# A change to a kernel

A Trainium2 kernel in raw Bass for eight cores. Each change is traced through the code before it is run; then its result is given, and at the end why.

## The inputs

From the reference program:

~~~python
kernel_name = 'mk_seq_preln_d2_jaxref_1024_8b3606'
~~~

The reference program's inputs, by name, type and shape, before any split over the cores:

~~~text
L0_attn_x: float32 [8, 2048, 1024]
L0_attn_Wq: float32 [1024, 1024]
L0_attn_bq: float32 [1024]
L0_attn_Wk: float32 [1024, 1024]
L0_attn_bk: float32 [1024]
L0_attn_Wv: float32 [1024, 1024]
L0_attn_bv: float32 [1024]
L0_attn_Wo: float32 [1024, 1024]
L0_attn_bo: float32 [1024]
L0_attn_decay_params: float32 [16, 2]
L0_attn_mix_weights: float32 [16, 2]
L0_ffn_weight: float32 [1024, 1024]
L0_ffn_bias: float32 [1024]
L1_attn_Wq: float32 [1024, 1024]
L1_attn_bq: float32 [1024]
L1_attn_Wk: float32 [1024, 1024]
L1_attn_bk: float32 [1024]
L1_attn_Wv: float32 [1024, 1024]
L1_attn_bv: float32 [1024]
L1_attn_Wo: float32 [1024, 1024]
L1_attn_bo: float32 [1024]
L1_attn_ln_gamma: float32 [1024]
L1_attn_ln_beta: float32 [1024]
L1_ffn_w_gate: float32 [2816, 1024]
L1_ffn_w_up: float32 [2816, 1024]
L1_ffn_w_down: float32 [1024, 2816]
~~~

## The kernel

This version passes the check below. Parts that the changes do not touch are left out, as marked.

~~~python
import numpy as np
import ml_dtypes
from contextlib import ExitStack
import concourse.bass as bass
import concourse.mybir as mybir
from concourse.bass_utils import run_bass_kernel_spmd
F32 = mybir.dt.float32
BF16 = mybir.dt.bfloat16
F16 = mybir.dt.float16
AF = mybir.ActivationFunctionType
ALU = mybir.AluOpType
AX = mybir.AxisListType
# ... lines 13 to 15 left out
NT = T // 128
# ... lines 17 to 24 left out
class Space:
    def __init__(self, nc, prefix, at):
        self.nc, self.prefix, self.at = nc, prefix, at
    def __call__(self, name, shape, dtype):
        size = int(np.prod(shape[1:])) * mybir.dt.size(dtype)
        t = self.nc.alloc_sbuf_tensor_at(self.prefix + name, shape, dtype, offset=self.at)
        self.at += (size + 31) // 32 * 32
        assert self.at <= SB_END, (self.prefix + name, self.at)
# ... lines 33 to 35 left out
        self.sem = nc.alloc_semaphore(name)
# ... lines 37 to 40 left out
class Common:
    def __init__(self, nc):
# ... lines 43 to 45 left out
        self.lst = sp("lst", [128, NT * 16], F32)
        self.bo = [sp(f"bo{i}", [1, D], BF16) for i in range(2)]
        sp.at = SB_LOW + 8192
# ... lines 49 to 52 left out
        self.rest = sp.at
# ... lines 54 to 60 left out
def layer_norm_stats(v, x, lst, c, bn, nbn, mean_var):
    for i in range(2):
        v.bn_stats(lst[:, c + 6 * i:c + 6 * i + 6], x[:, i * 512:(i + 1) * 512]).then_inc(bn, 1)
    v.wait_ge(bn, nbn)
    v.bn_aggr(lst[:, c + 12:c + 14], lst[:, c:c + 12]).then_inc(mean_var, 1)
FP8 = mybir.dt.float8e4
U16 = mybir.dt.uint16
ROUND = float(2 ** 22)
def block_scales(v, dv, xg, bm, nblk, qmax, eps):
    v.wait_ge(dv.sem, dv.n)
    v.tensor_reduce(bm[:, 0:nblk].unsqueeze(2), xg, AX.X, ALU.max,
# ... lines 72 to 74 left out
    v.tensor_scalar(bm[:, nblk:2 * nblk], bm[:, 0:nblk], 1.0 / qmax, eps,
                    ALU.mult, ALU.max).then_inc(dv.sem, dv.up())
    yield
    v.wait_ge(dv.sem, dv.n)
    v.reciprocal(bm[:, 2 * nblk:3 * nblk], bm[:, nblk:2 * nblk]).then_inc(dv.sem, dv.up())
    yield
def quant_fp6(v, dv, x_ap, out_ap, scr, nblk, done, blk=32):
    W = nblk * blk
    bm, q = scr["bm"], scr["q8"]
    xg = x_ap.rearrange("p (n i) -> p n i", i=blk)
    yield from block_scales(v, dv, xg, bm, nblk, 7.5, 1e-30)
    rb = bm[:, 2 * nblk:3 * nblk].unsqueeze(2).broadcast_to([128, nblk, blk])
    scb = bm[:, nblk:2 * nblk].unsqueeze(2).broadcast_to([128, nblk, blk])
    qg = q[:, 0:W].rearrange("p (n i) -> p n i", i=blk)
    v.wait_ge(dv.sem, dv.n)
    v.tensor_scalar_mul(bm[:, 2 * nblk:3 * nblk], bm[:, 2 * nblk:3 * nblk], 2.0 ** -6).then_inc(dv.sem, dv.up())
    yield
    v.tensor_scalar_mul(bm[:, nblk:2 * nblk], bm[:, nblk:2 * nblk], 2.0 ** 6).then_inc(dv.sem, dv.up())
    yield
    v.wait_ge(dv.sem, dv.n)
    v.tensor_tensor(qg, xg, rb, ALU.mult, saturate=False).then_inc(dv.sem, dv.up())
    yield
    v.wait_ge(dv.sem, dv.n)
    v.tensor_tensor(out_ap.rearrange("p (n i) -> p n i", i=blk), qg, scb, ALU.mult).then_inc(done, 1)
    yield
class Prep:
    def __init__(self, nc, nm, at, jobs, slab, quant, blk):
        sb = Space(nc, nm, at)
        self.units = [(w, s, c, s0, ww) for w, s, nch, width, ww in jobs
                      for c in range(nch) for s0 in range(0, width, ww)]
# ... lines 105 to 107 left out
        self.scr["bm"] = sb("bm", [128, 3 * slab // blk], F32)
# ... lines 109 to 143 left out
class Prep4:
    def __init__(self, nc, nm, at, jobs):
        sb = Space(nc, nm, at)
        self.units = [(w, s, c, s0, ww) for w, s, nch, width, ww in jobs
                      for c in range(nch) for s0 in range(0, width, ww)]
# ... lines 149 to 151 left out
        self.bm = [sb(f"bm{i}", [128, 192], F32) for i in range(2)]
# ... lines 153 to 156 left out
        self.step = [nc.alloc_semaphore(f"{nm}lane_steps{i}") for i in range(2)]
# ... lines 158 to 178 left out
    def lane(self, v, lane):
        for u in range(lane, len(self.units), 2):
            ww = self.units[u][4]
            nb, k, sem = ww // 16, 7 * (u // 2), self.step[lane]
            y, q, mag, bm, x = self.y[lane], self.q[lane], self.mag[lane], self.bm[lane], self.wch[u % 4]
# ... lines 184 to 188 left out
            v.tensor_reduce(bm[:, 0:nb].unsqueeze(2), xg, AX.X, ALU.max, apply_absolute_value=True).then_inc(sem, 1)
            yield
            v.wait_ge(sem, k + 1)
            v.tensor_scalar(bm[:, 64:64 + nb], bm[:, 0:nb], 1.0 / 6.0, 1e-12, ALU.mult, ALU.max).then_inc(sem, 1)
            yield
            v.wait_ge(sem, k + 2)
            v.reciprocal(bm[:, 128:128 + nb], bm[:, 64:64 + nb]).then_inc(sem, 1)
            yield
            v.wait_ge(sem, k + 3)
            v.tensor_tensor(yg, xg, bm[:, 128:128 + nb].unsqueeze(2).broadcast_to([128, nb, 16]), ALU.mult).then_inc(sem, 1)
# ... lines 199 to 204 left out
            v.scalar_tensor_tensor(out=y[:, 0:ww], in0=mag[:, 0:ww], scalar=1.5 * ROUND, in1=y[:, 0:ww],
                                   op0=ALU.max, op1=ALU.add).then_inc(sem, 1)
            yield
            v.wait_ge(sem, k + 6)
            v.scalar_tensor_tensor(out=q[:, 0:ww], in0=mag[:, 0:ww], scalar=1.5 * ROUND, in1=y[:, 0:ww],
                                   op0=ALU.max, op1=ALU.subtract).then_inc(sem, 1)
# ... lines 211 to 214 left out
            v.tensor_tensor(self.wqb[u % 4][:, 0:ww].rearrange("p (n i) -> p n i", i=16),
                            q[:, 0:ww].rearrange("p (n i) -> p n i", i=16),
                            bm[:, 64:64 + nb].unsqueeze(2).broadcast_to([128, nb, 16]), ALU.mult).then_inc(self.quantised, 1)
# ... lines 218 to 227 left out
def build_fused():
# ... lines 229 to 233 left out
    def attn_dram(layer, pre):
        d = {}
        for nm, shape in (("wqT", [D, D]), ("wkT", [D, D]), ("wvT", [D, D]),
                          ("woT", [D, D]), ("bq_pc", [128, NC]), ("bk_pc", [128, NC]),
                          ("bv_row", [1, D]), ("bo_row", [1, D])):
            d[nm] = nc.dram_tensor(pre + nm, shape, F32, kind="ExternalInput")
# ... lines 240 to 271 left out
def heads(nc, dv, pre, layer, cm, dram, x_d, prep):
    ctx = ExitStack()
    sb = Space(nc, pre, cm.rest)
    def ps(name, shape, dtype=F32):
        return ctx.enter_context(nc.psum_tensor(pre + name, shape, dtype))
    def sem(name):
        return nc.alloc_semaphore(pre + name)
    LAG = 3 if layer == 0 else 2
    NE, NM = LAG + 2, 3
# ... lines 281 to 285 left out
    if layer == 0:
        lst = sb("lst", [128, 2 * 16], F32)
# ... lines 288 to 293 left out
        xt = [a32[:, i * D:(i + 1) * D] for i in range(2)] + [qkb[j][1].bitcast(F32)[:, 0:D] for j in range(2)]
# ... lines 295 to 297 left out
        assert sb.at <= cm.wo_at
# ... lines 299 to 307 left out
    lnd, rc, at = sem("sums_log"), sem("recip"), sem("attn_written")
    if layer == 0:
        bv_in, wv_in, c_one, eye_in = sem("bv_in"), sem("wv_in"), sem("ones_set"), sem("eye_in")
        x_in = [sem(f"x_in{i}") for i in range(4)]
        bn, mv_s, ln_s, rstd_s, u_s = sem("bn"), sem("mean_var"), sem("ln_var"), sem("rstd"), sem("u_written")
        tr, cp = sem("transposed"), sem("u_fm_copied")
# ... lines 314 to 319 left out
    def gpsimd_heads(g):
# ... lines 321 to 323 left out
        for hp in range(NHP):
# ... lines 325 to 333 left out
            for j, src in enumerate((dram["wqT"], dram["wkT"])):
                g.dma_start(out=wqk[hp % 2][:, j * D:(j + 1) * D].rearrange("p (c f) -> p c f", c=NC),
                            in_=src.ap().rearrange("(c p) f -> p c f", p=128)
# ... lines 337 to 348 left out
    def sync_heads(sp):
        def load_x(t):
            if t >= 4:
                sp.wait_ge(u_s, t - 3)
            sp.dma_start(out=xt[t % 4], in_=x_d.ap()[t * 128:(t + 1) * 128, :]).then_inc(x_in[t % 4], 16)
        if layer == 0:
# ... lines 355 to 359 left out
            sp.dma_start(out=bvb, in_=dram["bv_row"].ap().broadcast_to([128, D])).then_inc(bv_in, 16)
            sp.dma_start(out=dist, in_=cm.dist.ap().broadcast_to([16, NG])).then_inc(dist_in, 16)
# ... lines 362 to 374 left out
    def vector_heads(v):
        def decays():
# ... lines 377 to 380 left out
            v.tensor_scalar(dm[:, 2:4], dm[:, 2:4], dm[:, 4:5], None, ALU.subtract).then_inc(mix_v, 1)
        def mix():
            v.wait_ge(mix_a, 2)
            v.tensor_reduce(dm[:, 5:6], dm[:, 2:4], AX.X, ALU.add).then_inc(mix_v, 1)
            v.wait_ge(mix_v, 4)
            v.reciprocal(dm[:, 6:7], dm[:, 5:6]).then_inc(mix_v, 1)
            v.wait_ge(mix_v, 5)
            v.tensor_scalar(dm[:, 2:4], dm[:, 2:4], dm[:, 6:7], 0.125, ALU.mult, ALU.mult).then_inc(mix_v, 1)
        def table(k):
            cw = min(1024, NG - 1024 * k)
            v.wait_ge(g_a, 2 * k + 2)
            v.tensor_tensor(gtab[:, 1024 * k:1024 * k + cw], gtmp[0][:, 0:cw], gtmp[1][:, 0:cw], ALU.add).then_inc(g_v, 1)
        def stats(t):
            v.wait_ge(x_in[t % 4], 16 * (t // 4 + 1))
            if t >= 2:
                v.wait_ge(u_s, t - 1)
            layer_norm_stats(v, xt[t % 4], lst, (t % 2) * 16, bn, 2 * t + 2, mv_s)
        def normalise(t):
            c0 = (t % 2) * 16
            v.wait_ge(rstd_s, t + 1)
            if t >= 2:
                v.wait_ge(tr, t - 1)
            v.tensor_scalar(ubf[t % 2], xt[t % 4], lst[:, c0 + 12:c0 + 13], lst[:, c0 + 14:c0 + 15],
                            ALU.subtract, ALU.mult).then_inc(u_s, 1)
        def v_copy(t):
# ... lines 406 to 408 left out
            v.tensor_tensor(v_all[:, t * D:(t + 1) * D], psS[t % 2][:], bvb, ALU.add).then_inc(ve, 1)
        if layer == 0:
# ... lines 411 to 413 left out
            stats(0)
            for t in range(NT):
                if t + 1 < NT:
                    stats(t + 1)
# ... lines 418 to 432 left out
        def weigh(b):
            v.wait_ge(rc, b + 1)
            v.tensor_mul(attn[:, (b // 4) * T + (b % 4) * 512:(b // 4) * T + (b % 4 + 1) * 512],
                         pA[b % 2][:], rec[:]).then_inc(at, 1)
        def qk_copy(i):
# ... lines 438 to 441 left out
            v.tensor_scalar(qkb[j][hp % 2][:, ts * 512:(ts + 1) * 512], pqk(i)[:],
                            (bq, bk)[j][:, hp:hp + 1], None, ALU.add).then_inc(qe, 1)
        if layer == 0:
            for g in range(NSTEP):
                hp, qb, kc = g // 64, g // 16 % 4, g % 16
                if g % 64 == 0:
                    v.wait_ge(em_in[hp % 2], 32 * (hp // 2 + 1))
                c0 = (T - 1) + qb * 512 - kc * 128
# ... lines 450 to 456 left out
                v.tensor_tensor(m3, p3, e3, ALU.mult).then_inc(mk, 1)
# ... lines 458 to 474 left out
    def scalar_heads(s):
        def rstd(t):
            c0 = (t % 2) * 16
            s.wait_ge(mv_s, t + 1)
            s.activation(out=lst[:, c0 + 15:c0 + 16], in_=lst[:, c0 + 13:c0 + 14], func=AF.Ln, bias=epsb[:, 0:1]).then_inc(ln_s, 1)
            s.wait_ge(ln_s, t + 1)
            s.activation(out=lst[:, c0 + 14:c0 + 15], in_=lst[:, c0 + 15:c0 + 16], func=AF.Exp,
                         scale=np.float32(-0.5)).then_inc(rstd_s, 1)
        def u_copy(t):
            s.wait_ge(tr, t + 1)
            s.activation(out=u_fm[:].rearrange("p (c w) -> p c w", c=NC)[:, :, t * 128:(t + 1) * 128],
                         in_=ptr[t % 2][:].rearrange("p (c w) -> p c w", c=NC), func=AF.Identity,
                         bias=np.float32(0.0)).then_inc(cp, 1)
        def qk_copy(i):
# ... lines 489 to 492 left out
            s.activation(out=qkb[j][hp % 2][:, ts * 512:(ts + 1) * 512], in_=pqk(i)[:], func=AF.Identity,
                         bias=(bq, bk)[j][:, hp:hp + 1]).then_inc(qe, 1)
        def table(k):
# ... lines 496 to 500 left out
            for n in range(2):
                s.activation(out=gtmp[n][:, 0:cw], in_=dist[:, 1024 * k:1024 * k + cw], func=AF.Exp, scale=dm[:, n:n + 1],
                             bias=dm[:, 2 + n:3 + n]).then_inc(g_a, 1)
        if layer == 0:
            s.wait_ge(c_one, 1)
            rstd(0)
            for t in range(NT):
                if t + 1 < NT:
                    rstd(t + 1)
# ... lines 510 to 524 left out
        def recip(b):
# ... lines 526 to 528 left out
            if b:
                s.wait_ge(at, b)
            s.activation(out=rec[:], in_=lsum[:], func=AF.Exp, scale=np.float32(-1.0)).then_inc(rc, 1)
        for g in range(NSTEP):
# ... lines 533 to 539 left out
            else:
                s.wait_ge(sc, g + 1)
                s.activation(out=ebf[g % NE][:], in_=psS[g % 2][:], func=AF.Exp,
                             scale=np.float32(0.125)).then_inc(ex, 1)
# ... lines 544 to 546 left out
    def tensor_heads(pe):
        def transposes(t):
# ... lines 549 to 555 left out
            inst.then_inc(tr, 1)
# ... lines 557 to 568 left out
        def qk_project(i, c):
            hp, (j, ts) = i // 8, GROUPS[i % 8]
            if c == 0:
# ... lines 572 to 575 left out
                elif i >= 2:
# ... lines 577 to 594 left out
        def scores(g):
            hp, qb, kc = g // 64, g // 16 % 4, g % 16
            qsl, ksl = slice(qb * 512, (qb + 1) * 512), slice(kc * 128, (kc + 1) * 128)
# ... lines 598 to 605 left out
        def weighted(g):
            hp, b, kc = g // 64, g // 16, g % 16
            vb = kc * D + hp * 128
            e, first, last = ebf[g % NE], kc == 0, kc == NT - 1
            pe.wait_ge(ex, g + 1)
            if first and b >= 2:
                pe.wait_ge(at, b - 1)
            pe.matmul(pA[b % 2][0:64, :], v_all[:, vb:vb + 64], e[:, 0:512], start=first, stop=last, tile_position=(0, 0))
            pe.matmul(pA[b % 2][64:128, :], v_all[:, vb + 64:vb + 128], e[:, 512:1024], start=first, stop=last,
# ... lines 615 to 617 left out
            pe.matmul(pB[0:64, :], ones[:, 0:64], e[:, 0:512], start=first, stop=last, tile_position=(0, 0))
            pe.matmul(pB[64:128, :], ones[:, 0:64], e[:, 512:1024], start=first, stop=last,
# ... lines 620 to 635 left out
def rows0(nc, cm, dA, dC, x_d, y_d, stg, fb_d):
    ctx = ExitStack()
    sb = Space(nc, "r0_", cm.rest)
    def ps(name, shape, dtype=F32):
        return ctx.enter_context(nc.psum_tensor("r0_" + name, shape, dtype))
    def sem(name):
        return nc.alloc_semaphore("r0_" + name)
# ... lines 643 to 647 left out
    lstb = cm.lst
    xt = [sb(f"xt{i}", [128, D], F32) for i in range(4)]
    u32 = sb("u32", [128, D], F32)
    q8, bm = sb("q8", [128, D], FP8), sb("bm", [128, 3 * 32], F32)
    xqb, xqT = [sb(f"xqb{i}", [128, D], BF16) for i in range(2)], [sb(f"xqT{i}", [128, D], BF16) for i in range(2)]
    ub = [sb(f"ub{i}", [128, D], BF16) for i in range(3)]
    assert sb.at <= cm.wo_at
# ... lines 655 to 658 left out
    om, oa, bna, mva, rsa, ua = sem("projected"), sem("added"), sem("bn"), sem("mean_var"), sem("rstd"), sem("u")
# ... lines 660 to 664 left out
    def sync_r0(sp):
        def load(t):
            if t >= 4:
                sp.wait_ge(st[t % 4], 16 * (t // 4))
            sp.dma_start(out=xt[t % 4][:], in_=x_d.ap()[t * 128:(t + 1) * 128, :]).then_inc(x_in[t % 4], 16)
# ... lines 670 to 674 left out
        sp.dma_start(out=bvb[:], in_=dC["bv_row"].ap().broadcast_to([128, D])).then_inc(bv_in, 16)
        for t in range(NT):
# ... lines 677 to 679 left out
            sp.dma_start(out=y_d.ap()[t * 128:(t + 1) * 128, :], in_=xt[t % 4][:]).then_inc(st[t % 4], 16)
# ... lines 681 to 684 left out
    def gpsimd_r0(g):
# ... lines 686 to 690 left out
        for hp in range(2):
            for j, src in enumerate((dC["wqT"], dC["wkT"])):
                g.dma_start(out=cm.wqk[hp][:, j * D:(j + 1) * D].rearrange("p (c f) -> p c f", c=NC),
                            in_=src.ap().rearrange("(c p) f -> p c f", p=128)
                            [:, :, hp * 128:(hp + 1) * 128]).then_inc(cm.qk_in[1][hp], 16)
    def vector_r0(v):
        def quant(t):
# ... lines 698 to 702 left out
            v.tensor_reduce(bm[:, 0:32].unsqueeze(2), u3, AX.X, ALU.max, apply_absolute_value=True).then_inc(q.sem, q.up())
            v.wait_ge(q.sem, q.n)
            v.tensor_scalar(bm[:, 32:64], bm[:, 0:32], 2.0 ** 6 / 7.5, 2.0 ** 6 * 1e-30, ALU.mult, ALU.max).then_inc(q.sem, q.up())
            v.wait_ge(q.sem, q.n)
            v.reciprocal(bm[:, 64:96], bm[:, 32:64]).then_inc(q.sem, q.up())
            v.wait_ge(q.sem, q.n)
            v.tensor_tensor(q3, u3, bm[:, 64:96].unsqueeze(2).broadcast_to([128, 32, 32]), ALU.mult,
# ... lines 710 to 713 left out
            v.tensor_tensor(xqb[t % 2][:].rearrange("p (n i) -> p n i", i=32), q3,
                            bm[:, 32:64].unsqueeze(2).broadcast_to([128, 32, 32]), ALU.mult).then_inc(xq, 1)
        for t in range(NT + 3):
            if t < NT:
                v.wait_ge(x_in[t % 4], 16 * (t // 4 + 1))
                v.wait_ge(om, t + 1)
                v.tensor_add(xt[t % 4][:], po[:], xt[t % 4][:]).then_inc(oa, 1)
# ... lines 721 to 723 left out
                layer_norm_stats(v, xt[t % 4], lsta, (t % 2) * 16, bna, 2 * t + 2, mva)
            if 3 <= t:
# ... lines 726 to 728 left out
                v.tensor_tensor(v_all[:, (t - 3) * D:(t - 2) * D], pv[:], bvb[:], ALU.add).then_inc(vc, 1)
            if t < NT:
                quant(t)
            if 1 <= t <= NT:
# ... lines 733 to 735 left out
                v.tensor_add(xt[k % 4][:], pf[:], xt[k % 4][:]).then_inc(fa, 1)
                v.wait_ge(fa, k + 1)
                layer_norm_stats(v, xt[k % 4], lstb, k * 16, bnb, 2 * k + 2, mvb)
    def scalar_r0(s):
        def rstd(lst, c, out):
            s.activation(out=lst[:, c:c + 1], in_=lst[:, c + 13:c + 14], func=AF.Ln, bias=cm.epsb[:, 0:1]).then_inc(small.sem, small.up())
            s.wait_ge(small.sem, small.n)
            s.activation(out=lst[:, c + 14:c + 15], in_=lst[:, c:c + 1], func=AF.Exp, scale=np.float32(-0.5)).then_inc(small.sem, small.up())
            s.activation(out=lst[:, c + 1:c + 2], in_=lst[:, c + 12:c + 13], func=AF.Copy, scale=np.float32(-1.0)).then_inc(small.sem, small.up())
            s.wait_ge(small.sem, small.n)
            s.activation(out=lst[:, c + 15:c + 16], in_=lst[:, c + 1:c + 2], func=AF.Copy, scale=lst[:, c + 14:c + 15]).then_inc(out, 1)
        for t in range(NT + 2):
            if t < NT:
                c = (t % 2) * 16
                s.wait_ge(mva, t + 1)
                rstd(lsta, c, rsa)
# ... lines 752 to 754 left out
                s.activation(out=u32[:], in_=xt[t % 4][:], func=AF.Identity, scale=lsta[:, c + 14:c + 15],
                             bias=lsta[:, c + 15:c + 16]).then_inc(ua, 1)
# ... lines 757 to 766 left out
            if 1 <= t <= NT:
                k, c = t - 1, (t - 1) * 16
                s.wait_ge(mvb, k + 1)
                rstd(lstb, c, rsb)
# ... lines 771 to 773 left out
                s.activation(out=ub[k % 3][:], in_=xt[k % 4][:], func=AF.Identity, scale=lstb[:, c + 14:c + 15],
                             bias=lstb[:, c + 15:c + 16]).then_inc(ubs, 1)
# ... lines 776 to 843 left out
def rows1(nc, cm, dram, x_d, y_d, stgs):
    ctx = ExitStack()
    sb = Space(nc, "r1_", SB_LOW + 8192 + NHP * T * 2 + NC * D * 2)
    def ps(name, shape, dtype=F32):
        return ctx.enter_context(nc.psum_tensor("r1_" + name, shape, dtype))
    def sem(name):
        return nc.alloc_semaphore("r1_" + name)
    attn, ones, wo, lst = cm.attn, cm.ones, cm.wo[1], cm.lst
    gb = sb("gb", [128, 2 * D], F32)
    xt = [sb(f"xt{i}", [128, D], F32) for i in range(3)]
# ... lines 854 to 857 left out
    first_down = -(-(sb.at - WD_AT) // (2 * D))
# ... lines 859 to 861 left out
    om, us, ya, bn, mv, ln, rs, zs, xb, xo = (sem("projected"), sem("u"), sem("y"), sem("bn"), sem("mean_var"),
                                              sem("ln_var"), sem("rstd"), sem("z"), sem("x_beta"), sem("x_next"))
    chunks = [(wgT, stgs[0], c, I_DIM) for c in range(NC)] + [(wuT, stgs[1], c, I_DIM) for c in range(NC)]
    chunks += [(wdT, stgs[2], c, D) for c in range(first_down, NI)]
    def sync_r1(sp):
        def load(t):
            if t >= 3:
                sp.wait_ge(st[t % 3], 16 * (t // 3))
            sp.dma_start(out=xt[t % 3][:], in_=x_d.ap()[t * 128:(t + 1) * 128, :]).then_inc(x_in[t % 3], 16)
# ... lines 871 to 873 left out
                         transpose=True).then_inc(cm.w_loaded, 16)
        load(0)
        sp.dma_start(out=gb[:], in_=dram["gb"].ap().broadcast_to([128, 2 * D])).then_inc(gb_in, 16)
        load(1)
        done = 0
        for t in range(NT):
            if t + 2 < NT:
                load(t + 2)
            while done < len(chunks) * (t + 1) // NT:
                weights(done)
                done += 1
            sp.wait_ge(xo, t + 1)
            sp.dma_start(out=y_d.ap()[t * 128:(t + 1) * 128, :], in_=xt[t % 3][:]).then_inc(st[t % 3], 16)
        for i in range(3):
            sp.wait_ge(st[i], 16 * len(range(i, NT, 3)))
    def gpsimd_r1(g):
        g.wait_ge(gb_in, 16)
        for t in range(NT):
            g.wait_ge(us, t + 1)
            g.tensor_tensor(xt[t % 3][:], xt[t % 3][:], gb[:, D:2 * D], ALU.add).then_inc(xb, 1)
    def vector_r1(v):
        def finish(t):
            c = (t % 2) * 16
            v.wait_ge(rs, t + 1)
            v.wait_ge(zs, t + 1)
            v.wait_ge(xb, t + 1)
            v.scalar_tensor_tensor(out=xt[t % 3][:], in0=yv[t % 2][:], scalar=lst2[:, c + 14:c + 15], in1=xt[t % 3][:],
                                   op0=ALU.mult, op1=ALU.add).then_inc(xo, 1)
        v.wait_ge(gb_in, 16)
        for t in range(NT):
            c = (t % 2) * 16
            v.wait_ge(us, t + 1)
            v.wait_ge(om, t + 1)
            v.tensor_add(yv[t % 2][:], po[t % 2][:], yv[t % 2][:]).then_inc(ya, 1)
            v.wait_ge(ya, t + 1)
            if t >= 2:
                v.wait_ge(xo, t - 1)
            layer_norm_stats(v, yv[t % 2], lst2, c, bn, 2 * t + 2, mv)
            if t:
                finish(t - 1)
            v.wait_ge(mv, t + 1)
            v.scalar_tensor_tensor(out=yv[t % 2][:], in0=yv[t % 2][:], scalar=lst2[:, c + 12:c + 13], in1=gb[:, 0:D],
                                   op0=ALU.subtract, op1=ALU.mult).then_inc(zs, 1)
        finish(NT - 1)
    def scalar_r1(s):
        def u(t):
            c = t * 16
            s.wait_ge(x_in[t % 3], 16 * (t // 3 + 1))
            if t >= 2:
                s.wait_ge(xo, t - 1)
            s.activation(out=yv[t % 2][:], in_=xt[t % 3][:], func=AF.Identity, scale=lst[:, c + 14:c + 15],
                         bias=lst[:, c + 15:c + 16]).then_inc(us, 1)
        u(0)
        for t in range(NT):
            c = (t % 2) * 16
            s.wait_ge(mv, t + 1)
            s.activation(out=lst2[:, c + 15:c + 16], in_=lst2[:, c + 13:c + 14], func=AF.Ln, bias=cm.epsb[:, 0:1]).then_inc(ln, 1)
            s.wait_ge(ln, t + 1)
            s.activation(out=lst2[:, c + 14:c + 15], in_=lst2[:, c + 15:c + 16], func=AF.Exp, scale=np.float32(-0.5)).then_inc(rs, 1)
            if t + 1 < NT:
                u(t + 1)
    def tensor_r1(pe):
        pe.wait_ge(cm.wo_in[1], 16)
        for t in range(NT):
            if t >= 2:
                pe.wait_ge(ya, t - 1)
            for fs in range(2):
                fsl = slice(fs * 512, (fs + 1) * 512)
                for g in range(NHP):
                    pe.matmul(po[t % 2][:, fsl], attn[:, g * T + t * 128:g * T + (t + 1) * 128],
                              wo[:, g * D + fs * 512:g * D + (fs + 1) * 512], start=(g == 0), stop=False)
                inst = pe.matmul(po[t % 2][:, fsl], ones[0:1, :], cm.bo[1][0:1, fsl], start=False, stop=True)
            inst.then_inc(om, 1)
    with nc.Block() as block:
        block.sync(sync_r1)
        block.gpsimd(gpsimd_r1)
        block.vector(vector_r1)
        block.scalar(scalar_r1)
        block.tensor(tensor_r1)
    ctx.close()
# ... lines 954 to 967 stand in the diff
        if m >= LT:
            groups.append(("h", (m - LT) // NK, (m - LT) % NK))
        if k in (4, 5) and t + 1 < NT:
            groups.append(("x", t + 1, k - 4))
    return pieces, {p: n for n, p in enumerate(pieces)}, {p: n for n, p in enumerate(groups)}
def ffn1(nc, cm, x_d, y_d, stg_d, weights):
    ctx = ExitStack()
    sb = Space(nc, "f1_", SB_LOW + 8192)
    def ps(name, shape, dtype=F32):
# ... lines 977 to 983 stand in the diff
    xt = [sb(f"xt{i}", [128, D], F32) for i in range(3)]
    src = [sb(f"src{i}", [128, 512], F32) for i in range(2)]
# ... lines 986 to 993 stand in the diff
    ptr = [ps(f"ptr{i}", [128, 1024], BF16) for i in range(2)]
    pg, pu = [ps(f"pg{i}", [128, 512]) for i in range(2)], [ps(f"pu{i}", [128, 512]) for i in range(2)]
    pd = ps("pd", [128, 1024])
    mh_set, wd_in = sem("mh_set"), sem("wd_in")
    x_in, st = [sem(f"x_in{i}") for i in range(3)], [sem(f"stored{i}") for i in range(3)]
    bn, mean_var, var, rstd = sem("bn"), sem("mean_var"), sem("var_eps"), sem("rstd")
    gm, um, sil = sem("gate"), sem("up"), sem("gate_silu")
    sw, rd, scl, rcp, ys = sem("src_written"), sem("block_max"), sem("scale"), sem("recip"), sem("scaled")
# ... lines 1002 to 1007 stand in the diff
    def load(sp, t):
        if t >= 3:
            sp.wait_ge(st[t % 3], 16 * (t // 3))
        sp.dma_start(out=xt[t % 3][:], in_=x_d.ap()[t * 128:(t + 1) * 128, :]).then_inc(x_in[t % 3], 16)
    def sync_f1(sp):
        load(sp, 0)
        load(sp, 1)
        for ic in range(first_down):
            sp.dma_start(out=wdT[:, ic * D:(ic + 1) * D], in_=stg_d.ap()[:, ic * 128:(ic + 1) * 128],
                         transpose=True).then_inc(wd_in, 16)
        for t in range(NT):
            if t + 2 < NT:
                load(sp, t + 2)
            sp.wait_ge(ad, t + 1)
            sp.dma_start(out=y_d.ap()[t * 128:(t + 1) * 128, :], in_=xt[t % 3][:]).then_inc(st[t % 3], 16)
# ... lines 1023 to 1040 stand in the diff
            v.bn_aggr(lst[:, c + 12:c + 14], lst[:, c:c + 12]).then_inc(mean_var, 1)
            v.wait_ge(mean_var, t + 1)
            v.tensor_scalar_add(lst[:, c + 14:c + 15], lst[:, c + 13:c + 14], LNEPS).then_inc(var, 1)
        def add(t):
            v.wait_ge(dn, NK * (t + 1))
            v.tensor_add(xt[t % 3][:], pd[:], xt[t % 3][:]).then_inc(ad, 1)
# ... lines 1047 to 1088 stand in the diff
            v.wait_ge(ab, n + 1)
            if n >= 1:
                v.wait_ge(nq, n)
            v.scalar_tensor_tensor(out=tv[:, 0:w], in0=av[n % 2][:, 0:w], scalar=1.5 * ROUND, in1=yv[n % 2][:, 0:w],
                                   op0=ALU.max, op1=ALU.add).then_inc(ts, 1)
# ... lines 1094 to 1140 stand in the diff
            w = width(pieces[n])
            s.wait_ge(ys, n + 1)
# ... lines 1143 to 1148 stand in the diff
            if t >= 2:
                s.wait_ge(um, NK * (t - 1))
            s.activation(out=xqT[t % 2][:, half * 512:(half + 1) * 512], in_=ptr[e % 2][:, 0:512], func=AF.Identity,
                         bias=np.float32(0.0)).then_inc(ev, 1)
        def copy_h(m):
            p = ("h", m // NK, m % NK)
            e, w = group[p], width(p)
            s.wait_ge(tr, e + 1)
            if m >= 3:
# ... lines 1158 to 1183 stand in the diff
        def transposes(p):
            e, n = group[p], at[p]
            pe.wait_ge(qs, n + 1)
            if e >= 2:
                pe.wait_ge(ev, e - 1)
            for c in range(width(p) // 128):
                inst = pe.transpose(ptr[e % 2][:, c * 128:(c + 1) * 128], qb[n % NQ][:, c * 128:(c + 1) * 128], eye[:])
            inst.then_inc(tr, 1)
        def gate_up(m):
            t, k = m // NK, m % NK
            i0, i1 = ISL[k]
            if k == 0:
                pe.wait_ge(ev, group[("x", t, 1)] + 1)
            if m >= 2:
                pe.wait_ge(sil, m - 1)
            for c in range(NC):
                inst = pe.matmul(pg[m % 2][:, 0:i1 - i0], xqT[t % 2][:, c * 128:(c + 1) * 128],
# ... lines 1201 to 1207 stand in the diff
            inst.then_inc(um, 1)
        def down(m):
            t, k = m // NK, m % NK
            i0, i1 = ISL[k]
            if m == 0:
                pe.wait_ge(wd_in, 16 * first_down)
            pe.wait_ge(ev, group[("h", t, k)] + 1)
            if k == 0 and t:
                pe.wait_ge(ad, t)
            for ic in range(i0 // 128, i1 // 128):
                for fs in range(2):
                    inst = pe.matmul(pd[:, fs * 512:(fs + 1) * 512], hqT[m % 3][:, ic * 128 - i0:ic * 128 - i0 + 128],
                                     wdT[:, ic * D + fs * 512:ic * D + (fs + 1) * 512],
                                     start=(ic == 0), stop=(ic == NI - 1))
            inst.then_inc(dn, 1)
        transposes(("x", 0, 0))
        transposes(("x", 0, 1))
        pe.wait_ge(cm.w_loaded, 16 * (2 * NC + NI - first_down))
        for m in range(NT * NK + LT + 1):
            t, k = m // NK, m % NK
            if t < NT:
                gate_up(m)
            if LT <= m < NT * NK + LT:
                transposes(("h", (m - LT) // NK, (m - LT) % NK))
            if k in (4, 5) and t + 1 < NT:
                transposes(("x", t + 1, k - 4))
            if m > LT:
                down(m - LT - 1)
    with nc.Block() as block:
        block.sync(sync_f1)
        block.gpsimd(gpsimd_f1)
        block.vector(vector_f1)
        block.scalar(scalar_f1)
        block.tensor(tensor_f1)
    ctx.close()
def _attn_host_inputs(Wq, bq, Wk, bk, Wv, bv, Wo, bo):
    d = {}
    d["wqT"] = np.ascontiguousarray(Wq.T)
    d["wkT"] = np.ascontiguousarray(Wk.T)
    d["wvT"] = np.ascontiguousarray(Wv.T)
    d["woT"] = np.ascontiguousarray(Wo.T)
    d["bq_pc"] = np.ascontiguousarray(bq.reshape(NC, 128).T)
    d["bk_pc"] = np.ascontiguousarray(bk.reshape(NC, 128).T)
    d["bv_row"] = np.ascontiguousarray(bv.reshape(1, D))
    d["bo_row"] = np.ascontiguousarray(bo.reshape(1, D))
    return d
_progs = {}
def _get_prog(name, builder):
    if name not in _progs:
        _progs[name] = builder()
    return _progs[name]
def kernel(L0_attn_x, L0_attn_Wq, L0_attn_bq, L0_attn_Wk, L0_attn_bk,
           L0_attn_Wv, L0_attn_bv, L0_attn_Wo, L0_attn_bo,
           L0_attn_decay_params, L0_attn_mix_weights,
           L0_ffn_weight, L0_ffn_bias,
           L1_attn_Wq, L1_attn_bq, L1_attn_Wk, L1_attn_bk, L1_attn_Wv,
           L1_attn_bv, L1_attn_Wo, L1_attn_bo, L1_attn_ln_gamma,
           L1_attn_ln_beta, L1_ffn_w_gate, L1_ffn_w_up, L1_ffn_w_down):
    ncore = 8
    f32 = np.float32
    x = np.ascontiguousarray(np.asarray(L0_attn_x, dtype=f32))
    cores = list(range(ncore))
    ins = {}
    for pre, args in (
            ("a0_", (L0_attn_Wq, L0_attn_bq, L0_attn_Wk, L0_attn_bk,
                     L0_attn_Wv, L0_attn_bv, L0_attn_Wo, L0_attn_bo)),
            ("a1_", (L1_attn_Wq, L1_attn_bq, L1_attn_Wk, L1_attn_bk,
                     L1_attn_Wv, L1_attn_bv, L1_attn_Wo, L1_attn_bo))):
        h = _attn_host_inputs(*[np.asarray(a, f32) for a in args])
        ins.update({pre + k: v for k, v in h.items()})
    ins["a0_dpmix"] = np.ascontiguousarray(np.concatenate(
        [np.asarray(L0_attn_decay_params, f32), np.asarray(L0_attn_mix_weights, f32)], axis=1))
    ins["a1_gb"] = np.ascontiguousarray(np.concatenate(
        [np.asarray(L1_attn_ln_gamma, f32),
         np.asarray(L1_attn_ln_beta, f32)]).reshape(1, 2 * D))
    ins["f0_w"] = np.ascontiguousarray(np.asarray(L0_ffn_weight, f32))
    ins["f0_b_row"] = np.ascontiguousarray(np.asarray(L0_ffn_bias, f32).reshape(1, D))
    ins["f1_wg"] = np.ascontiguousarray(np.asarray(L1_ffn_w_gate, f32))
    ins["f1_wu"] = np.ascontiguousarray(np.asarray(L1_ffn_w_up, f32))
    ins["f1_wd"] = np.ascontiguousarray(np.asarray(L1_ffn_w_down, f32))
# ... lines 1288 to 1293 left out
~~~

## The check

Each version is built for the chip and then run in the instruction-level simulator with its race detector on. The run must end, and the outputs must be finite and agree with the reference within bounds. A version can fail by a data race, a semaphore race, a deadlock, NaN or inf, wrong values, a read of memory that it has not written, or a refusal by the build. The simulator fills memory that was never written with NaN and refuses most reads of bytes that still belong to an earlier tile.

## Change 1, to the kernel above

~~~diff
--- before.py
+++ after.py
@@ -954,14 +954,14 @@
     return wdT, wgT, wuT, first_down
 ISL = [(k * 512, min((k + 1) * 512, I_DIM)) for k in range(6)]
 NK = len(ISL)
-LT = 3
+LT = 4
 def ffn1_order():
     pieces = [("x", 0, 0), ("x", 0, 1)]
     for t in range(NT):
         for k in range(NK):
             pieces.append(("h", t, k))
-            if k in (1, 2) and t + 1 < NT:
-                pieces.append(("x", t + 1, k - 1))
+            if k in (0, 2) and t + 1 < NT:
+                pieces.append(("x", t + 1, k // 2))
     groups = [("x", 0, 0), ("x", 0, 1)]
     for m in range(NT * NK + LT):
         t, k = m // NK, m % NK
@@ -977,7 +977,7 @@
         return ctx.enter_context(nc.psum_tensor("f1_" + name, shape, dtype))
     def sem(name):
         return nc.alloc_semaphore("f1_" + name)
-    NQ = 6
+    NQ = 8
     wdT, wgT, wuT, first_down = weights
     eye, mh = cm.eye, sb("mh", [128, 1], F32)
     lst = sb("lst", [128, 2 * 16], F32)
@@ -986,8 +986,8 @@
     sg = [sb(f"sg{i}", [128, 512], F32) for i in range(2)]
     yv = [sb(f"y{i}", [128, 512], F32) for i in range(2)]
     av = [sb(f"a{i}", [128, 512], BF16) for i in range(2)]
-    tv, qv = sb("t", [128, 512], F32), sb("q", [128, 512], BF16)
-    bm = [sb(f"bm{i}", [128, 96], F32) for i in range(2)]
+    tv, qv = sb("t", [128, 512], F32), [sb(f"q{i}", [128, 512], BF16) for i in range(2)]
+    bm = [sb(f"bm{i}", [128, 96], F32) for i in range(4)]
     qb = [sb(f"qb{i}", [128, 512], BF16) for i in range(NQ)]
     xqT = [sb(f"xqT{i}", [128, D], BF16) for i in range(2)]
     hqT = [sb(f"hqT{i}", [128, 512], BF16) for i in range(3)]
@@ -1002,6 +1002,7 @@
     ab, ts, nq, qs = sem("magnitude"), sem("summed"), sem("rounded"), sem("quantised")
     tr, ev = sem("transposed"), sem("transposes_copied")
     dn, ad = sem("down"), sem("added")
+    nmr, xs = sem("negative_mean_rstd"), sem("x_normalised")
     pieces, at, group = ffn1_order()
     def width(p):
         return 512 if p[0] == "x" else ISL[p[2]][1] - ISL[p[2]][0]
@@ -1023,18 +1024,37 @@
         for i in range(3):
             sp.wait_ge(st[i], 16 * len(range(i, NT, 3)))
     def gpsimd_f1(g):
-        g.memset(mh[:], -0.5).then_inc(mh_set, 1)
-        g.wait_ge(mh_set, 1)
-        for t in range(NT):
+        def rstd_mean(t):
             c = (t % 2) * 16
             g.wait_ge(var, t + 1)
             g.tensor_tensor(lst[:, c + 15:c + 16], lst[:, c + 14:c + 15], mh[:], ALU.pow).then_inc(rstd, 1)
+            g.wait_ge(rstd, t + 1)
+            g.tensor_scalar(lst[:, c + 14:c + 15], lst[:, c + 12:c + 13], lst[:, c + 15:c + 16], -1.0,
+                            ALU.mult, ALU.mult).then_inc(nmr, 1)
+        def out(n):
+            w = width(pieces[n])
+            g.wait_ge(nq, n + 1)
+            if n >= NQ:
+                g.wait_ge(tr, group[pieces[n - NQ]] + 1)
+            g.tensor_tensor(qb[n % NQ][:, 0:w].rearrange("p (b i) -> p b i", i=16),
+                            qv[n % 2][:, 0:w].rearrange("p (b i) -> p b i", i=16),
+                            bm[n % 4][:, 32:32 + w // 16].unsqueeze(2).broadcast_to([128, w // 16, 16]),
+                            ALU.mult).then_inc(qs, 1)
+        g.memset(mh[:], -0.5).then_inc(mh_set, 1)
+        g.wait_ge(mh_set, 1)
+        rstd_mean(0)
+        for n in range(len(pieces)):
+            if n + 2 < len(pieces):
+                what, t, k = pieces[n + 2]
+                if what == "h" and k == 0 and t + 1 < NT:
+                    rstd_mean(t + 1)
+            out(n)
     def vector_f1(v):
         def stats(t):
             c = (t % 2) * 16
             v.wait_ge(x_in[t % 3], 16 * (t // 3 + 1))
             if t >= 2:
-                v.wait_ge(sw, at[("x", t - 2, 1)] + 1)
+                v.wait_ge(xs, 2 * t - 2)
             for i in range(2):
                 v.bn_stats(lst[:, c + 6 * i:c + 6 * i + 6], xt[t % 3][:, i * 512:(i + 1) * 512]).then_inc(bn, 1)
             v.wait_ge(bn, 2 * t + 2)
@@ -1047,42 +1067,41 @@
         def front_source(n):
             what, t, k = pieces[n]
             w = width(pieces[n])
-            if n >= 2:
-                v.wait_ge(ys, n - 1)
-            if what == "x":
-                c = (t % 2) * 16
-                v.wait_ge(rstd, t + 1)
-                v.tensor_scalar(src[n % 2][:], xt[t % 3][:, k * 512:(k + 1) * 512], lst[:, c + 12:c + 13],
-                                lst[:, c + 15:c + 16], ALU.subtract, ALU.mult).then_inc(sw, 1)
-            else:
+            if what == "h":
                 m = NK * t + k
+                if n >= 2:
+                    v.wait_ge(ys, n - 1)
                 v.wait_ge(um, m + 1)
                 v.wait_ge(sil, m + 1)
                 v.tensor_tensor(src[n % 2][:, 0:w], pu[m % 2][:, 0:w], sg[m % 2][:, 0:w], ALU.mult).then_inc(sw, 1)
         def front_max(n):
+            what, t, k = pieces[n]
             w = width(pieces[n])
-            v.wait_ge(sw, n + 1)
-            if n >= 2:
-                v.wait_ge(qs, n - 1)
-            v.tensor_reduce(bm[n % 2][:, 0:w // 16].unsqueeze(2), src[n % 2][:, 0:w].rearrange("p (b i) -> p b i", i=16),
+            if what == "h":
+                v.wait_ge(sw, NK * t + k + 1)
+            else:
+                v.wait_ge(xs, 2 * t + k + 1)
+            if n >= 4:
+                v.wait_ge(qs, n - 3)
+            v.tensor_reduce(bm[n % 4][:, 0:w // 16].unsqueeze(2), src[n % 2][:, 0:w].rearrange("p (b i) -> p b i", i=16),
                             AX.X, ALU.max, apply_absolute_value=True).then_inc(rd, 1)
         def front_scale(n):
             nb = width(pieces[n]) // 16
             v.wait_ge(rd, n + 1)
-            v.tensor_scalar(bm[n % 2][:, 32:32 + nb], bm[n % 2][:, 0:nb], 1.0 / 6.0, 1e-12,
+            v.tensor_scalar(bm[n % 4][:, 32:32 + nb], bm[n % 4][:, 0:nb], 1.0 / 6.0, 1e-12,
                             ALU.mult, ALU.max).then_inc(scl, 1)
         def front_recip(n):
             nb = width(pieces[n]) // 16
             v.wait_ge(scl, n + 1)
-            v.reciprocal(bm[n % 2][:, 64:64 + nb], bm[n % 2][:, 32:32 + nb]).then_inc(rcp, 1)
-        def front_scaled(n):
+            v.reciprocal(bm[n % 4][:, 64:64 + nb], bm[n % 4][:, 32:32 + nb]).then_inc(rcp, 1)
+        def scaled(n):
             w = width(pieces[n])
             v.wait_ge(rcp, n + 1)
             if n >= 2:
                 v.wait_ge(ts, n - 1)
             v.tensor_tensor(yv[n % 2][:, 0:w].rearrange("p (b i) -> p b i", i=16),
                             src[n % 2][:, 0:w].rearrange("p (b i) -> p b i", i=16),
-                            bm[n % 2][:, 64:64 + w // 16].unsqueeze(2).broadcast_to([128, w // 16, 16]),
+                            bm[n % 4][:, 64:64 + w // 16].unsqueeze(2).broadcast_to([128, w // 16, 16]),
                             ALU.mult).then_inc(ys, 1)
         def back_sum(n):
             w = width(pieces[n])
@@ -1094,47 +1113,46 @@
         def back_round(n):
             w = width(pieces[n])
             v.wait_ge(ts, n + 1)
-            if n >= 1:
-                v.wait_ge(qs, n)
-            v.scalar_tensor_tensor(out=qv[:, 0:w], in0=av[n % 2][:, 0:w], scalar=1.5 * ROUND, in1=tv[:, 0:w],
+            if n >= 2:
+                v.wait_ge(qs, n - 1)
+            v.scalar_tensor_tensor(out=qv[n % 2][:, 0:w], in0=av[n % 2][:, 0:w], scalar=1.5 * ROUND, in1=tv[:, 0:w],
                                    op0=ALU.max, op1=ALU.subtract).then_inc(nq, 1)
-        def back_out(n):
-            w = width(pieces[n])
-            v.wait_ge(nq, n + 1)
-            if n >= NQ:
-                v.wait_ge(tr, group[pieces[n - NQ]] + 1)
-            v.tensor_tensor(qb[n % NQ][:, 0:w].rearrange("p (b i) -> p b i", i=16),
-                            qv[:, 0:w].rearrange("p (b i) -> p b i", i=16),
-                            bm[n % 2][:, 32:32 + w // 16].unsqueeze(2).broadcast_to([128, w // 16, 16]),
-                            ALU.mult).then_inc(qs, 1)
+        N = len(pieces)
         stats(0)
-        for n in range(len(pieces) + 1):
-            last = n == len(pieces)
-            if n == 2:
-                back_sum(1)
-                back_round(1)
-                back_out(1)
-            if not last:
-                front_source(n)
-            if n and n != 2:
+        front_max(0)
+        front_max(1)
+        for step in (front_scale, front_recip, scaled):
+            step(0)
+            step(1)
+        for n in range(2):
+            back_sum(n)
+            back_round(n)
+        stats(1)
+        front_source(2)
+        front_max(2)
+        front_scale(2)
+        front_recip(2)
+        front_source(3)
+        front_max(3)
+        for n in range(2, N + 1):
+            if n < N:
+                scaled(n)
+            if n > 2:
                 back_sum(n - 1)
-            if not last:
-                front_max(n)
-            if n and n != 2:
+            if n + 1 < N:
+                front_scale(n + 1)
+            if n > 2:
                 back_round(n - 1)
-            if not last:
-                front_scale(n)
-            if n and n != 2:
-                back_out(n - 1)
-            if last:
-                break
-            front_recip(n)
-            what, t, k = pieces[n]
-            if what == "h" and k == 0 and t + 1 < NT:
-                stats(t + 1)
-            if what == "h" and k == LT and t:
-                add(t - 1)
-            front_scaled(n)
+            if n + 1 < N:
+                front_recip(n + 1)
+            if n + 2 < N:
+                what, t, k = pieces[n + 2]
+                if what == "h" and k == 0 and t + 1 < NT:
+                    stats(t + 1)
+                if what == "h" and k == LT + 1 and t:
+                    add(t - 1)
+                front_source(n + 2)
+                front_max(n + 2)
         add(NT - 1)
     def scalar_f1(s):
         def magnitude(n):
@@ -1143,6 +1161,21 @@
             if n >= 2:
                 s.wait_ge(nq, n - 1)
             s.activation(out=av[n % 2][:, 0:w], in_=yv[n % 2][:, 0:w], func=AF.Abs, scale=np.float32(ROUND)).then_inc(ab, 1)
+        def silu(m):
+            t, k = m // NK, m % NK
+            w = ISL[k][1] - ISL[k][0]
+            s.wait_ge(gm, m + 1)
+            if m >= 2:
+                s.wait_ge(sw, m - 1)
+            s.activation(out=sg[m % 2][:, 0:w], in_=pg[m % 2][:, 0:w], func=AF.Silu).then_inc(sil, 1)
+        def x_source(n):
+            what, t, k = pieces[n]
+            c = (t % 2) * 16
+            if n >= 2:
+                s.wait_ge(ys, n - 1)
+            s.wait_ge(nmr, t + 1)
+            s.activation(out=src[n % 2][:], in_=xt[t % 3][:, k * 512:(k + 1) * 512], func=AF.Identity,
+                         scale=lst[:, c + 15:c + 16], bias=lst[:, c + 14:c + 15]).then_inc(xs, 1)
         def copy_x(t, half):
             e = group[("x", t, half)]
             s.wait_ge(tr, e + 1)
@@ -1158,26 +1191,27 @@
                 s.wait_ge(dn, m - 2)
             s.activation(out=hqT[m % 3][:, 0:w], in_=ptr[e % 2][:, 0:w], func=AF.Identity,
                          bias=np.float32(0.0)).then_inc(ev, 1)
-        for n, (what, t, k) in enumerate(pieces):
-            m = NK * t + k
-            w = width(pieces[n])
-            if what == "h":
-                s.wait_ge(gm, m + 1)
-                if m >= 2:
-                    s.wait_ge(sw, at[("h", (m - 2) // NK, (m - 2) % NK)] + 1)
-                s.activation(out=sg[m % 2][:, 0:w], in_=pg[m % 2][:, 0:w], func=AF.Silu).then_inc(sil, 1)
-            if n and n != 2:
-                magnitude(n - 1)
-            if what == "h":
-                if m >= LT:
-                    copy_h(m - LT)
-                if k in (4, 5) and t + 1 < NT:
-                    copy_x(t + 1, k - 4)
-            elif n == 1:
-                magnitude(1)
-                copy_x(0, 0)
-                copy_x(0, 1)
-        magnitude(len(pieces) - 1)
+        x_source(0)
+        x_source(1)
+        magnitude(0)
+        magnitude(1)
+        copy_x(0, 0)
+        copy_x(0, 1)
+        silu(0)
+        silu(1)
+        for n in range(2, len(pieces)):
+            magnitude(n)
+            if n + 2 < len(pieces):
+                what, t, k = pieces[n + 2]
+                if what == "x":
+                    x_source(n + 2)
+                else:
+                    m = NK * t + k
+                    silu(m)
+                    if m >= LT:
+                        copy_h(m - LT)
+                    if k in (4, 5) and t + 1 < NT:
+                        copy_x(t + 1, k - 4)
         for m in range(NT * NK - LT, NT * NK):
             copy_h(m)
     def tensor_f1(pe):
@@ -1201,7 +1235,7 @@
                                  wgT[:, c * I_DIM + i0:c * I_DIM + i1], start=(c == 0), stop=(c == NC - 1))
             inst.then_inc(gm, 1)
             if m >= 2:
-                pe.wait_ge(sw, at[("h", (m - 2) // NK, (m - 2) % NK)] + 1)
+                pe.wait_ge(sw, m - 1)
             for c in range(NC):
                 inst = pe.matmul(pu[m % 2][:, 0:i1 - i0], xqT[t % 2][:, c * 128:(c + 1) * 128],
                                  wuT[:, c * I_DIM + i0:c * I_DIM + i1], start=(c == 0), stop=(c == NC - 1))
~~~

### Trace

1. The hunks in order:
 - `LT` goes from 3 to 4. In `ffn1_order` the x pieces move from after k = 1, 2 to after k = 0, 2, and the index becomes `k // 2`.
 - `NQ` goes from 6 to 8 (`qb` slots).
 - `qv` becomes two buffers and `bm` four.
 - New semaphores `nmr` and `xs`.
 - `gpsimd_f1`: `rstd_mean(t)` adds a negated mean times rstd into `lst` column c+14. `out(n)` takes over the `qb` product with `qs`.
 - `vector_f1`: `stats` waits on `xs`. `front_source` handles only "h" pieces, so `sw` counts only those. `front_max` waits on `sw` or `xs`. `bm` is indexed n % 4. `back_round` uses `qv[n % 2]`. `back_out` goes, and the main loop is rewritten two pieces ahead.
 - `scalar_f1`: new `silu(m)` and `x_source(n)`, new prologue and loop.
 - `tensor_f1`: the `pu` wait becomes `sw >= m - 1`.

2. Piece order. NT is 16: the heads use `kc = g % 16` with `last` at `kc == NT - 1`. For t = 0 the loop appends ("h",0,0), and since k = 0 is in (0, 2) it appends ("x",1,0) at once. The list starts: 0 = x00, 1 = x01, 2 = h00, 3 = x10, 4 = h01, 5 = h02, 6 = x11, 7 = h03, 8 = h04, 9 = h05, 10 = h10, 11 = x20. In the old order piece 3 was h01 and piece 4 was x10. Every prologue with fixed numbers has to match the new list.

3. Space. Growth is 1024 bytes for `qv`, 2 × 1024 for `qb` and 2 × 384 for `bm`, 3840 in all. The start offsets and the weight placement are in lines left out, so the total cannot be formed.

4. GpSimd `rstd_mean`. `g.tensor_tensor(lst[:, c + 15:c + 16], lst[:, c + 14:c + 15], mh[:], ALU.pow)` reads c+14 after `var`. The new `tensor_scalar` overwrites c+14 after `g.wait_ge(rstd, t + 1)`. Does anything still need the variance in c+14? The pow has completed by that wait, so no. `stats(t)` later rewrites the same columns after `v.wait_ge(xs, 2 * t - 2)`. For t = 2 this is 2, the two x pieces of t = 0, which are the last readers of that parity. All operands are SBUF fp32; the Trainium skill bars GpSimd from PSUM, and `out(n)` touches only `qb`, `qv` and `bm`, all in SBUF.

5. Reuse of `bm`, `qv`, `qb`. `front_max(n)` waits `qs >= n - 3`, which is `out(n-4)`, and that follows `nq`, `ts`, `ab` and `ys` of n-4, so all readers of the slot are done. `back_round(n)` waits `qs >= n - 1`, which is `out(n-2)`, the reader of `qv[n % 2]`. `out(n)` waits for the transpose of piece n-8. These close.

6. The changed count of `sw`. `front_source` increments it once per "h" piece, so after h piece m it is m+1. `silu(m)` waits `sw >= m - 1`, the reader of `sg` at m-2; the `pu` wait uses the same number. `front_max` of an "h" piece waits `NK * t + k + 1`, which is m+1. These agree.

7. GpSimd start-up against VectorE. At n = 0, `pieces[2]` is h00, so `rstd_mean(1)` stands before `out(0)` and waits `var >= 2`. Could that block the prologue? VectorE reaches `stats(1)` after `back_round(1)`. The prologue's `back_sum(1)` needs `nq >= 1` and `ab >= 2`, and `back_round` has no `qs` wait for n < 2. So `stats(1)` is reached with no help from `out(0)`. `var` becomes 2, then `out(0)` and `out(1)` run and PE transposes both x pieces. No cycle here.

8. ScalarE prologue: `x_source(0)` and `x_source(1)` take `xs` to 2. `magnitude(0)` and `magnitude(1)` need `ys` 1 and 2, given by `scaled(0)` and `scaled(1)`. `copy_x(0, 0)` and `copy_x(0, 1)` follow the transposes. `silu(0)` and `silu(1)` need `gm` 1 and 2: `gate_up(0)` and `gate_up(1)` need the two x copies and the weights, and no `sil` or `sw` wait applies for m < 2. PE passes both. `silu(1)` also has no `sw` wait. ScalarE then enters `for n in range(2, len(pieces))`.

9. Does the ScalarE prologue cover pieces 2 and 3? It issues `silu(0)` for piece 2 and `silu(1)`, which belongs to h01, piece 4. Piece 3 is x10 and needs `x_source(3)`. The loop's first look-ahead is `n + 2` = 4: `pieces[4]` is h01, m = 1, so `silu(1)` would be issued a second time. No trip calls `x_source(3)`; the calls are for 0, 1 and then only for n + 2 >= 4, beginning with piece 6.

10. VectorE after `stats(1)`: `front_source(2)` waits `um >= 1` and `sil >= 1`, both met. `front_max(2)` waits `sw >= 1`, met; `front_scale(2)` and `front_recip(2)` follow. `front_source(3)` finds "x" and issues nothing. `front_max(3)` takes the else branch with t = 1, k = 0: `v.wait_ge(xs, 2 * t + k + 1)` is `xs >= 3`. `xs` stands at 2.

11. Can `xs` reach 3 from any later ScalarE instruction? ScalarE's first loop instruction is `magnitude(2)`, which has `s.wait_ge(ys, n + 1)`, `ys >= 3`. `ys` is 2. The third increment comes from `scaled(2)`, the first call of VectorE's `for n in range(2, N + 1)`, which stands after `front_max(3)`. VectorE is held at `xs >= 3`; ScalarE is held at `ys >= 3`. The next x source, for piece 6, stands behind `magnitude(2)`, `magnitude(3)` and `magnitude(4)`. Each engine executes its own instruction stream in order, so neither wait can be passed. No other engine increments `xs` or `ys`.

12. The rest in brief. GpSimd stops in `out(2)` at `nq >= 3`. PE goes on through `gate_up(2)`, whose `sil >= 1` and `sw >= 1` are met, and stops in `gate_up(3)`, whose `pu` wait needs `sw >= 2`, or sooner. SyncE stops at `ad >= 1`. All five engines are parked. Had piece 3 been supplied, the second `silu(1)` would also have put `sil` one ahead of its count; that is a later fault that execution never meets.

13. Weighing. Buffer reuse, the new `lst` columns and the GpSimd operands close on the waits quoted. The unseen space total leaves a small doubt about the build. The certain fault is the ScalarE prologue, which still assumes pieces 2 and 3 are both "h" while the new order puts ("x",1,0) at index 3. It holds on every schedule: VectorE waits for `xs` 3 and ScalarE for `ys` 3, each behind the other. The forecast is a deadlock early in `ffn1`, before the first row tile is stored.

Verdict before the run: it deadlocks (chance of passing: 2 in 100).

### Result

The version deadlocked.

~~~text
DeadlockException: Deadlock detected!
simulate(): machine quiescent with 5 timeline(s) still parked — deadlock:
  Core 0: DVE waits for ACT, ACT waits for DVE.
  Core 0: DVE is stuck at I-21518 (EventSemaphore, just before kernel.py:1086): f1_x_normalised (Sem248) is 2 and must be >= 3. ACT I-24084 (Activation, kernel.py:1177) would add 1, but comes 16 instructions after I-24068, where ACT is stuck; 28 more instructions would add to it.
  Core 0: ACT is stuck at I-24068 (EventSemaphore, just before kernel.py:1163): f1_scaled (Sem238) is 2 and must be >= 3. DVE I-21522 (TensorTensor, kernel.py:1102) would add 1, but comes 4 instructions after I-21518, where DVE is stuck; 125 more instructions would add to it.
  Core 0: PE is stuck at I-25263 (EventSemaphore, just before kernel.py:1240): f1_src_written (Sem234) is 1 and must be >= 2. DVE I-21530 (TensorTensor, kernel.py:1076) would add 1, but comes 12 instructions after I-21518, where DVE is stuck; 94 more instructions would add to it.
  Core 0: SP is stuck at I-20962 (EventSemaphore, just before kernel.py:1023): f1_added (Sem246) is 0 and must be >= 1. DVE I-21784 (TensorTensor, kernel.py:1066) would add 1, but comes 266 instructions after I-21518, where DVE is stuck; 15 more instructions would add to it.
  Core 0: PL is stuck at I-21039 (EventSemaphore, just before kernel.py:1039): f1_rounded (Sem241) is 2 and must be >= 3. DVE I-21544 (TensorScalarPtr, kernel.py:1118) would add 1, but comes 26 instructions after I-21518, where DVE is stuck; 125 more instructions would add to it.
~~~

## Trying a fix

Step 9 found it, and steps 10 and 11 closed the cycle. DVE's `f1_x_normalised` is 2 of 3 at `front_max(3)`; ACT's `f1_scaled` is 2 of 3 at `magnitude(2)`. The prologue must issue `x_source(3)` and leave `silu(1)` to the look-ahead.

~~~diff
--- before.py
+++ after.py
@@ -1199,5 +1199,5 @@
         copy_x(0, 1)
         silu(0)
-        silu(1)
+        x_source(3)
         for n in range(2, len(pieces)):
             magnitude(n)
~~~

`x_source(3)` waits for `ys` 2 and `nmr` 2, both reachable before VectorE stops at `front_max(3)`, and lifts `xs` to 3. `silu(1)` is then issued once, by the look-ahead at piece 4, so `sil` matches its count. In the steady loop the `qs`, `tr`, `ev`, `dn` and `ad` waits all point to earlier work, and the tail copies four pieces. The run passed the build, so the build does not refuse the space; a race hidden by the early stop or in left-out lines is the main remaining risk. Chance of passing: 90 in 100.

The patched version passed the check.

The run confirms that the one-line patch ends the deadlock and hides no second fault from the check; it was not run on a chip. The patch cures the fault: the missing call is supplied and the repeated one removed, each with the waits inside it, and no other wait is changed. Nothing of the change is given up, neither the look-ahead of two pieces nor the moved GpSimd work.

## Why change 1 failed

A wait is met only if its increment does not stand, on its own engine, behind a wait that depends on it. The rule comes from the code's counts and from the Trainium skill's architecture page: each engine has its own instruction stream and synchronises only through semaphores. Before the change, VectorE's `front_source` wrote the x pieces itself and ScalarE's loop walked every piece. A chip would hang by the same counts (not run).

The trace in hindsight. Step 9 decided it, and steps 10 and 11 gave the two waits and their values, which the message confirms. The parked engines of step 12 match it too.

Step 3 rested on left-out lines for the space total; the run reached the simulator, so the build did not refuse this version. The second fault, the extra `sil` count in step 12, is absent from the patched version, where `silu(1)` is issued only in the loop. The buffer and operand closures in steps 4 to 6 agree with the passing run, which settles nothing about the chip.

To carry over. When a change reorders a shared list of work pieces, check every prologue with fixed indices, and the look-ahead at which its loop takes over, against the new list: each engine must issue each of its steps for a piece exactly once.
